# A change to a kernel

A Trainium2 kernel in raw Bass. Each change is traced through the code before it is run; then its result is given, and at the end why.

## The inputs

From the reference program:

~~~python
kernel_name = 'mk_gps_d1_gnn_r16_1ee476'
~~~

The reference program's inputs, by name, type and shape:

~~~text
x: float32 [625, 512]
src: int32 [10000]
dst: int32 [10000]
edge_type_2: int32 [10000]
L0_gnn_basis1: float32 [30, 512, 512]
L0_gnn_att1: float32 [2, 30]
L0_gnn_gate_w1: float32 [2, 512, 1]
L0_gnn_root1: float32 [512, 512]
L0_gnn_bias1: float32 [512]
L0_gnn_basis2: float32 [30, 512, 512]
L0_gnn_att2: float32 [2, 30]
L0_gnn_gate_w2: float32 [2, 512, 1]
L0_gnn_root2: float32 [512, 512]
L0_gnn_bias2: float32 [512]
L0_mix_w: float32 [256, 512]
L0_mix_Wkqv: float32 [512, 1536]
L0_mix_bkqv: float32 [1536]
L0_mix_Wo: float32 [512, 512]
L0_mix_bo: float32 [512]
L0_mix_W1: float32 [512, 512]
L0_mix_b1: float32 [512]
L0_mix_W2: float32 [512, 512]
L0_mix_b2: float32 [512]
L0_mix_g1: float32 [512]
L0_mix_be1: float32 [512]
L0_mix_g2: float32 [512]
L0_mix_be2: float32 [512]
L0_ffn_Wr_sp: float32 [512, 8]
L0_ffn_br_sp: float32 [8]
L0_ffn_Wr_fq: float32 [512, 8]
L0_ffn_br_fq: float32 [8]
L0_ffn_Ws1: float32 [512, 128]
L0_ffn_bs1: float32 [128]
L0_ffn_Ws2: float32 [128, 512]
L0_ffn_bs2: float32 [512]
L0_ffn_W1_sp: float32 [8, 512, 128]
L0_ffn_b1_sp: float32 [8, 128]
L0_ffn_W2_sp: float32 [8, 128, 512]
L0_ffn_b2_sp: float32 [8, 512]
L0_ffn_W1_fq: float32 [8, 512, 128]
L0_ffn_b1_fq: float32 [8, 128]
L0_ffn_W2_fq: float32 [8, 128, 512]
L0_ffn_b2_fq: float32 [8, 512]
~~~

## The kernel

This version passes the check below. Parts that the changes do not touch are left out, as marked.

~~~python
from contextlib import ExitStack
import concourse.bass as bass
from concourse import mybir
F32, F32R, F16 = mybir.dt.float32, mybir.dt.float32r, mybir.dt.float16
I32, I16 = mybir.dt.int32, mybir.dt.int16
ALU, ACT, AX = mybir.AluOpType, mybir.ActivationFunctionType, mybir.AxisListType
RMAX = bass.bass_isa.ReduceOp.max
NODES, D = 625, 512
NT, TP = 5, 125
NPAD, HALF = 628, 314
KT = D // 128
EDGES, TE = 10000, 125
ET = EDGES // TE
TB, GROUPS = 4, ET // 4
CW = 626
CB = CW // 2
REL_KEY = 1000
EXACT = 4096
REL, BASES = 2, 30
GB = 8
NG = (BASES + GB - 1) // GB
QI = 16
CHUNKS = D // QI // 4
PARTS = 2 * CHUNKS * NG
WIDE = 6 * NG
M = 256
E, FF = 8, 128
BANK = 512
def gnn_mix_ffn(nc, x, src, dst, edge_type, basis1, att1, gate_w1, root1, bias1, basis2, att2, gate_w2,
# ... lines 30 to 32 left out
    with ExitStack() as ctx:
        def sem(name):
            return ctx.enter_context(nc.semaphore(name))
        top = [16512]
        def region(size):
            at = top[0]
            top[0] += -(-size // 32) * 32
            assert top[0] <= 229344, top[0]
            return at
        def place(name, shape, dtype, at):
            return nc.alloc_sbuf_tensor_at(name, shape, dtype, offset=-(-at // 32) * 32)
        def own(name, shape, dtype=F32):
            n = {F32: 4, F32R: 4, I32: 4, F16: 2, I16: 2}[dtype]
            for s in shape[1:]:
                n *= s
            return place(name, shape, dtype, region(n))
        ident = own("ident", [128, 128])
        colv = own("colv", [128, 45])
# ... lines 51 to 135 left out
        kq_hi = place("kq_hi", [128, KT, NPAD], F32R, r_u)
        kq_lo = place("kq_lo", [128, KT, NPAD], F32R, r_u + KB628)
# ... lines 138 to 187 left out
        XR = 3
# ... lines 189 to 198 left out
        ps = ctx.enter_context(nc.psum_tensor("ps", [128, 8, BANK], F32))
        rel_dram = [nc.dram_tensor(f"rel_dram{l}", (KT, REL, CHUNKS, QI, D), F32, kind="Internal").ap()
                    for l in range(2)]
        route_dram = nc.dram_tensor("route_dram", (2 * E, NPAD), F32, kind="Internal").ap()
# ... lines 203 to 235 left out
        kq_mm, kq_hi_done, sq_ready, kq_ready, sq_summed, xd_mm, xd_ready = (
            sem("kq_mm"), sem("kq_hi_done"), sem("sq_ready"), sem("kq_ready"), sem("sq_summed"), sem("xd_mm"), sem("xd_ready"))
        feat_mm, feat_exp, feat_ready, qp_t, qpt_ready = (
            sem("feat_mm"), sem("feat_exp"), sem("feat_ready"), sem("qp_t"), sem("qpt_ready"))
# ... lines 240 to 254 left out
        NX = 2 * E + 1
        HIDDEN = [(0, 0), (1, 0), (0, 1), (1, 1)] + [(e, h) for e in range(2, NX) for h in range(2)]
        HID_AT = {eh: n for n, eh in enumerate(HIDDEN)}
        HB = 6
# ... lines 259 to 262 left out
        LOADED = {"k": 0, "q": 1, "v": 2, "Wo": 3, "W1": 4, "W2": 5, "root1": 6, "root2": 7}
        ORDER = ["k", "q", "v", "Wo", "W1", "W2", "rel1_0", "root1", "rel1_1", "rel2_0", "root2", "rel2_1"]
        PIECE = {name: n for n, name in enumerate(ORDER)}
        SPLIT_OF_LOAD = [PIECE[name] for name in LOADED]
        def piece(name):
            s = PIECE[name]
            return s, piece_hi[s % 2 if s else 2], piece_lo[s % 2 if s else 2]
# ... lines 270 to 278 left out
        BACK = [(0, 1), (1, 4), (4, 8), (8, 16)]
        C_G1, C_BE1, C_G2, C_BE2, C_BK, C_B1, C_EXP = 0, 4, 8, 12, 16, 24, 28
        AGG = [0, 1, 2, 5, 6]
        UB = [7, 4, 3]
        LB = [7, 4]
        def u_bank(i):
            return LB[i % 2] if i < 2 * NT else (3, 4, 7)[(i - 2 * NT) % 3]
        COUNT_BANK = [[0, 1], [2, 7]]
        def basis_turn(i):
            if i < WIDE:
                return i % 8, i // 8 + 1
            return i % 4, (WIDE - 1 - i % 4) // 8 + 1 + (i - WIDE) // 4 + 1
        def rel_bank(ch):
            return 3 + ch % 2 if ch < 2 * CHUNKS - 2 else 3
# ... lines 293 to 295 left out
            def load_part(i):
                ch, g = divmod(i, NG)
                nb = min(GB, BASES - g * GB)
                slot, _ = basis_turn(i)
                if i >= WIDE:
                    sp.wait_ge(basis_used, i - 4 + 1)
                elif i >= 8:
                    sp.wait_ge(basis_used, i - 8 + 1)
                sp.dma_start(ring[slot][0:nb * QI, :], basis_rows[ch // CHUNKS][ch % CHUNKS, g * GB:g * GB + nb]
                             ).then_inc(basis_in[slot], 16)
            def store_chunk(ch):
                sp.wait_ge(rel_evac, ch + 1)
                sp.dma_start(rel_dram[ch // CHUNKS][:, :, ch % CHUNKS].rearrange("t r q n -> (t r) q n"),
                             stag[:, ch % 2, :]).then_inc(rel_out[ch % 2], 16)
            def read_relations(l):
                for s in rel_out:
                    sp.wait_ge(s, 16 * (CHUNKS // 2) * (l + 1))
                if l == 0:
                    sp.wait_ge(piece_used, PIECE["k"] + 1)
                else:
                    sp.wait_ge(split_done, PIECE["rel1_1"] + 1)
                for t in range(KT):
                    sp.dma_start(w_raw[:, t, :, :], rel_dram[l][t].rearrange("r c q n -> (c q) r n")
                                 ).then_inc(rel_back[t], 16)
            def load_piece(name):
                n = LOADED[name]
                if n >= 2:
                    sp.wait_ge(split_done, SPLIT_OF_LOAD[n - 2] + 1)
                for s in piece_src[name]:
                    sp.dma_start(piece_raw[n % 2][:, :, :], s).then_inc(raw_in[n % 2], 16)
# ... lines 326 to 372 left out
            def load_expert(e):
                if e == 0:
                    sp.wait_ge(split_done, PIECE["root2"] + 1)
                if e >= XR:
                    sp.wait_ge(ex_split, e - XR + 1)
                sp.dma_start(ex_raw[:, e % XR, 0, :].rearrange("p (t f) -> p t f", t=KT),
                             ex_w1[e].rearrange("(p t) f -> p t f", p=128)).then_inc(ex_in[e % XR], 16)
                sp.dma_start(ex_raw[:, e % XR, 1, :], ex_w2[e]).then_inc(ex_in[e % XR], 16)
# ... lines 381 to 400 left out
        def _(pool):
            n = [0]
            def own_step(ins):
                ins.then_inc(pool_own, 1)
                n[0] += 1
                pool.wait_ge(pool_own, n[0])
# ... lines 407 to 437 left out
            def power(k, t):
                pool.wait_ge(var_ready, k)
                pool.tensor_tensor(rstd[:, t:t + 1], veps[:, t:t + 1], neg_half_pow[:, t:t + 1], ALU.pow).then_inc(rstd_ready, 1)
# ... lines 441 to 467 left out
            for t in range(NT):
                pool.wait_ge(xt_hi_done, t + 1)
                pool.tensor_tensor(xt_lo[:, :, t * TP:(t + 1) * TP], xt_tmp[t % 2][:], xt_hi[:, :, t * TP:(t + 1) * TP].bitcast(F32),
                                   ALU.subtract).then_inc(xt_ready, 1)
            pool.wait_ge(count_ready, NT)
            pool.partition_all_reduce(count_max[:], count_acc[:], TP, RMAX).then_inc(count_bound, 1)
# ... lines 474 to 479 left out
            for t in range(NT):
                pool.wait_ge(yn_ready, t + 1)
                pool.tensor_tensor(y[:, t, :], y[:, t, :], bias_row[0:TP, 4, :], ALU.add).then_inc(y_plus_b, 1)
            split("W2")
            split("rel1_0")
# ... lines 485 to 487 left out
            for t in range(NT):
                pool.wait_ge(xm_ready, t + 1)
                pool.tensor_tensor(y[:, t, :], y[:, t, :], x_again[:, t, :], ALU.add).then_inc(xm_plus_x, 1)
            split("rel2_0")
            split("root2")
# ... lines 493 to 498 left out
            own_step(pool.tensor_copy(router_hi[:], router_raw[:]))
            pool.tensor_tensor(router_lo[:], router_raw[:], router_hi[:].bitcast(F32), ALU.subtract).then_inc(router_w_ready, 1)
            def split_expert(e):
                pool.wait_ge(ex_hi_done, e + 1)
                raw, hi, lo = ex_raw[:, e % XR], ex_hi[:, e % 4], ex_lo[:, e % 4]
                pool.tensor_tensor(lo, raw, hi.bitcast(F32), ALU.subtract).then_inc(ex_split, 1)
            split_expert(0)
            split_expert(1)
# ... lines 507 to 517 left out
            own_step(pool.tensor_copy(route_hi[:], route_t[:]))
            pool.tensor_tensor(route_lo[:], route_t[:], route_hi[:].bitcast(F32), ALU.subtract).then_inc(route_split, 1)
            for e in range(4, NX):
                split_expert(e)
                t = e - 5
                if 0 <= t < NT:
                    pool.wait_ge(x1n_ready, t + 1)
                    pool.tensor_tensor(x1[:, t, :], x1[:, t, :], bias_row[0:TP, 5, :], ALU.add).then_inc(x1_plus_b, 1)
        @block.vector
        def _(dve):
            n = [0]
            def own_step(ins):
                ins.then_inc(dve_own, 1)
                n[0] += 1
                dve.wait_ge(dve_own, n[0])
            def stats(source, t):
                own_step(dve.bn_stats(bn[:, t, :], source))
                own_step(dve.bn_aggr(stat[:, t, :], bn[:, t, :]))
            def add_eps(t):
                dve.tensor_scalar(veps[:, t:t + 1], stat[:, t, 1:2], 1e-5, None, ALU.add).then_inc(var_ready, 1)
            def normalise(target, source, t):
                return dve.tensor_scalar(target, source, stat[:, t, 0:1], rstd[:, t:t + 1], ALU.subtract, ALU.mult)
# ... lines 540 to 547 left out
            own_step(dve.tensor_scalar(key_r[:], edge_f[:, 2, :], 0.0, float(REL_KEY), ALU.not_equal, ALU.mult))
            dve.tensor_tensor(key_r[:], key_r[:], edge_f[:, 1, :], ALU.add).then_inc(key_ready, 1)
            dve.tensor_reduce(mnmx[:, 0:1], edge_f[:, 1, :], AX.X, ALU.min).then_inc(dve_own, 1)
            n[0] += 1
# ... lines 552 to 560 left out
            for j in range(NT):
                dve.tensor_scalar(key_m[:, j], keys[:, 1], float(-TP * j), None, ALU.add).then_inc(dve_own, 1)
                n[0] += 1
            dve.wait_ge(dve_own, n[0])
            dve.wait_ge(ident_ready, 1)
            dve.tensor_reduce(sel_q[:], ident[:].rearrange("p (b q) -> p q b", b=GB), AX.X, ALU.add).then_inc(dve_own, 1)
            n[0] += 1
            sel_q_made = n[0]
            dve.wait_ge(bound_max, 1)
            own_step(dve.tensor_scalar(range_f[:, 1, :], bound_all[0:1, 1, :], 1.0, None, ALU.max))
            own_step(dve.tensor_scalar(range_f[:, 0, :], bound_all[0:1, 0, :], -1.0, float(GROUPS), ALU.mult, ALU.add))
            own_step(dve.tensor_scalar(bound_all[0:1, 0, :], range_f[:, 1, :], -1.0, None, ALU.add))
            own_step(dve.tensor_tensor(range_f[:, 0, :], range_f[:, 0, :], bound_all[0:1, 0, :], ALU.min))
            own_step(dve.tensor_tensor(range_f[:, 2, :], range_f[:, 1, :], range_f[:, 0, :], ALU.subtract))
            dve.tensor_copy(range_i[:], range_f[:]).then_inc(range_ready, 1)
            dve.wait_ge(range_ready, 1)
            turn = dve.alloc_register("turn")
            dve.reg_mov(turn, 0)
            for j in range(NT):
# ... lines 580 to 592 left out
                if j == 0:
# ... lines 594 to 596 left out
                    dve.tensor_tensor(a, att_col[:].rearrange("p l g r -> p (l g r)").unsqueeze(2).to_broadcast([128, 2 * NG * REL, QI]),
                                      sel_q[:].unsqueeze(1).to_broadcast([128, 2 * NG * REL, QI]), ALU.mult).then_inc(sel_ready, 1)
                    dve.wait_ge(gate_w_hi, 1)
                    gate_ps = ps[:, 5, 64:64 + 2 * KT * REL]
                    dve.tensor_tensor(gate_lo[:].rearrange("p l t r -> p (l t r)"), gate_ps,
                                      gate_hi[:].rearrange("p l t r -> p (l t r)").bitcast(F32), ALU.subtract).then_inc(gate_w_ready, 1)
                if j == 2:
                    for c in range(2):
                        dve.wait_ge(wt_hi_done, c + 1)
                        dve.tensor_tensor(wt_lo[:, 2 * c:2 * c + 2, :], ps[:, 5 + c, :].rearrange("p (t m) -> p t m", t=2),
                                          wt_hi[:, 2 * c:2 * c + 2, :].bitcast(F32), ALU.subtract).then_inc(wt_ready, 1)
            def halves(b):
                return ps[:, b:b + 2, 0:HALF]
            def in_halves(ap):
                return ap.rearrange("p (h m) -> p h m", h=2)
            def project(z):
                for c in range(KT):
                    i = KT * z + c
                    if z and c == 0:
                        dve.wait_ge(ksum_mm, 1)
                        dve.tensor_copy(ksum[:], ps[0:TP, 2, M:2 * M]).then_inc(ksum_ready, 1)
                    if c:
                        dve.wait_ge(sq_ready, i + 1)
                        if c >= 2:
                            dve.wait_ge(sq_summed, (KT - 1) * z + c - 1)
                        dve.tensor_tensor(sq_sum[:], sq_sum[:], square[:], ALU.add).then_inc(sq_summed, 1)
                    dve.wait_ge(kq_hi_done, i + 1)
                    dve.scalar_tensor_tensor(out=in_halves(kq_lo[:, c, :]), in0=halves((0, 5)[c % 2]),
                                             scalar=colv[:, C_BK + i:C_BK + i + 1],
                                             in1=in_halves(kq_hi[:, c, :]).bitcast(F32),
                                             op0=ALU.add, op1=ALU.subtract).then_inc(kq_ready, 1)
                dve.wait_ge(xd_mm, z + 1)
                dve.tensor_copy(xd[:], ps[0:TP, 2, 0:NT]).then_inc(xd_ready, 1)
                for t in range(NT):
                    i = NT * z + t
                    dve.wait_ge(feat_exp, i + 1)
                    if z == 0:
                        dve.tensor_scalar(kp[:, t, :], feat[:, i % 2, :], 1.0 / 16, None, ALU.mult).then_inc(feat_ready, 1)
                    else:
                        dve.tensor_scalar(feat[:, i % 2, :], feat[:, i % 2, :], 1.0 / 16, None, ALU.mult).then_inc(feat_ready, 1)
                        dve.wait_ge(feat_ready, i + 1)
                        if t == 0:
                            dve.wait_ge(ksum_ready, 1)
                        dve.tensor_tensor(qk[:], feat[:, i % 2, :], ksum[:], ALU.mult).then_inc(d_part, 1)
                        dve.wait_ge(d_part, t + 1)
                        own_step(dve.tensor_reduce(d_sum[:, t:t + 1], qk[:], AX.X, ALU.add))
                        if t == 0:
                            own_step(dve.memset(qpt[:, :, NODES:NPAD], 0.0))
                        dve.wait_ge(qp_t, t + 1)
                        dve.tensor_copy(qpt[:, :, t * TP:(t + 1) * TP],
                                        ps[:, (0, 1)[t % 2], 0:2 * TP].rearrange("p (c m) -> p c m", c=2)).then_inc(qpt_ready, 1)
            project(0)
# ... lines 649 to 653 left out
            for t in range(NT):
                dve.wait_ge(v_mm, t + 1)
                dve.wait_ge(smalls_in, 16 * 6)
                dve.tensor_tensor(v[:, t, :], ps[0:TP, (6, 5)[t % 2], :], bias_row[0:TP, 2, :], ALU.add).then_inc(v_ready, 1)
            dve.wait_ge(v_ready, NT)
            dve.wait_ge(feat_mm, 2 * NT)
            for t in range(NT):
                dve.tensor_tensor(y[:, t, :], v[:, t, :], bias_row[0:TP, 3, :], ALU.add).then_inc(dve_own, 1)
                n[0] += 1
            dve.wait_ge(qp_hi_done, 1)
            dve.tensor_tensor(qp_lo, qpt[:], qp_hi.bitcast(F32), ALU.subtract).then_inc(qp_ready, 1)
            dve.wait_ge(kv_mm, 1)
            dve.wait_ge(kv_hi_done, 1)
            dve.tensor_tensor(kvt_lo[:].rearrange("p (b c) m -> p b (c m)", b=2), ps[:, 0:2, :],
                              kvt_hi[:].rearrange("p (b c) m -> p b (c m)", b=2).bitcast(F32), ALU.subtract).then_inc(kv_ready, 1)
            own_step(dve.tensor_scalar(rec[:], d_sum[:], 1e-8, None, ALU.add))
            own_step(dve.reciprocal(rec[:], rec[:]))
            dve.wait_ge(kvw_hi_done, 1)
            dve.tensor_tensor(kvw_lo[:], ps[:, 5:7, :], kvw_hi[:].bitcast(F32), ALU.subtract).then_inc(kvw_ready, 1)
            dve.wait_ge(dve_own, n[0])
            def normalise_y(t):
                dve.wait_ge(rstd_ready, 2 + t + 1)
                if t >= 2:
                    dve.wait_ge(h2_t, t - 1)
                normalise(yn[:, t % 2, :], y[:, t, :], t).then_inc(yn_ready, 1)
# ... lines 679 to 688 left out
            for t in range(NT):
                dve.wait_ge(h2_hi_done, t + 1)
                dve.tensor_tensor(h2t_lo[:, :, t * TP:(t + 1) * TP], h2_tmp[t % 2][:], h2t_hi[:, :, t * TP:(t + 1) * TP].bitcast(F32),
                                  ALU.subtract).then_inc(h2t_ready, 1)
                if t == 1:
                    normalise_y(4)
            for c in range(KT):
                dve.wait_ge(act_done, c + 1)
                own_step(dve.tensor_copy(act_hi[:, c, :], act_tmp[:, c % 2, :]))
                dve.tensor_tensor(act_lo[:, c, :], act_tmp[:, c % 2, :], act_hi[:, c, :].bitcast(F32), ALU.subtract).then_inc(act_ready, 1)
            def rest_of_transposed(i, t):
                dve.wait_ge(hT_hi, i + 1)
                dve.tensor_tensor(ht_lo[:, :, t * TP:(t + 1) * TP], ps[:, LB[t % 2], 0:KT * TP].rearrange("p (t m) -> p t m", t=KT),
                                  ht_hi[:, :, t * TP:(t + 1) * TP].bitcast(F32), ALU.subtract).then_inc(hT_ready, 1)
            for t in range(NT):
                dve.wait_ge(w2_mm, t + 1)
                dve.wait_ge(y_plus_b, t + 1)
                dve.tensor_tensor(y[:, t, :], ps[0:TP, AGG[t], :], y[:, t, :], ALU.add).then_inc(xm_ready, 1)
                rest_of_transposed(t, t)
            many = dve.value_load(many_i[0:1, 0:1], min_val=0, max_val=1)
            def messages(l):
                dve.wait_ge(gates_ready, l + 1)
                for r in range(REL):
                    a = 2 * l + r
                    for t in range(NT):
                        i = a * NT + t
                        dve.wait_ge(u_hi_done, i + 1)
                        dve.scalar_tensor_tensor(out=u_lo[l][:, t, :], in0=ps[0:TP, u_bank(i), :], scalar=gates[:, t, r:r + 1],
                                                 in1=u_hi[l][:, t, :].bitcast(F32), op0=ALU.mult, op1=ALU.subtract).then_inc(u_ready, 1)
                    with dve.If(many):
                        dve.wait_ge(cf_ready, (a + 1) * NT)
# ... lines 720 to 724 left out
            for t in range(NT):
                dve.wait_ge(agg_done, t + 1)
                if t >= 2:
                    dve.wait_ge(hT_t, NT + t - 1)
                dve.tensor_tensor(row_tmp[:, t % 2, :], ps[0:TP, AGG[t], :], bias_row[0:TP, 0, :], ALU.add).then_inc(h_added, 1)
                if t >= 2:
                    rest_of_transposed(NT + t - 2, t - 2)
# ... lines 732 to 734 left out
            def x1_of(t):
                dve.wait_ge(agg_done, NT + t + 1)
                dve.wait_ge(xm_plus_x, t + 1)
                if t == 0:
                    dve.wait_ge(split_done, PIECE["rel2_1"] + 1)
                own_step(dve.tensor_tensor(x1[:, t, :], ps[0:TP, AGG[t], :], y[:, t, :], ALU.add))
                stats(x1[:, t, :], t)
                add_eps(t)
            def x1_rest(t):
                dve.wait_ge(x1_hi_done, t + 1)
                dve.tensor_tensor(x1t_lo[:, :, t * TP:(t + 1) * TP], ps[:, AGG[t], 0:KT * TP].rearrange("p (t m) -> p t m", t=KT),
                                  x1t_hi[:, :, t * TP:(t + 1) * TP].bitcast(F32), ALU.subtract).then_inc(x1t_ready, 1)
            for t in range(NT + 3):
                if t < NT:
# ... lines 749 to 752 left out
            def gate_hidden(e, h):
# ... lines 754 to 767 left out
                own_step(dve.tensor_copy(hi, source))
                dve.tensor_tensor(lo, source, hi.bitcast(F32), ALU.subtract).then_inc(hg_ready, 1)
                hidden_done[0] += 1
            gate_hidden(0, 0)
# ... lines 772 to 774 left out
            def over(ap):
                return ap.rearrange("p t b -> p (t b)").unsqueeze(2).to_broadcast([TP, 2 * NT, E])
            def flat(a):
                return a[:].rearrange("p t b e -> p (t b) e")
            own_step(dve.tensor_reduce(lmax[:].rearrange("p t b -> p (t b)"), lg, AX.X, ALU.max))
            dve.tensor_tensor(flat(shifted), lg, over(lmax[:]), ALU.subtract).then_inc(shift_ready, 1)
            own_step(dve.tensor_tensor(flat(score), lg, over(lmax[:]), ALU.is_equal))
            own_step(dve.tensor_tensor(flat(score), flat(score), flat(rank), ALU.mult))
# ... lines 783 to 796 left out
            for t in range(NT):
                dve.wait_ge(ffn_mm, t + 1)
                dve.wait_ge(x1_plus_b, t + 1)
                if t >= 2:
                    dve.wait_ge(stored[t % 2], 16 * (t // 2))
                dve.tensor_tensor(final[:, t % 2, :], ps[0:TP, AGG[t], :], x1[:, t, :], ALU.add).then_inc(final_ready, 1)
        @block.scalar
        def _(act):
            def halves(b):
                return ps[:, b:b + 2, 0:HALF]
            def in_halves(ap):
                return ap.rearrange("p (h m) -> p h m", h=2)
            def evac_relation(ch):
                act.wait_ge(rel_sum, ch + 1)
                if ch >= 2:
                    act.wait_ge(rel_out[ch % 2], 16 * (ch // 2))
                act.activation(stag[:, ch % 2, :], ps[:, rel_bank(ch), :], ACT.Copy).then_inc(rel_evac, 1)
# ... lines 814 to 823 left out
            act.activation(att_col[n_all:128, :, 0:NG - 1, :].rearrange("p l g r -> p l (g r)"),
                           ps[n_all:128, 5, 96:96 + 2 * NG * REL].rearrange("p (l g) -> p l g", l=2)[:, :, 0:(NG - 1) * REL],
                           ACT.Copy).then_inc(att_col_ready, 1)
            act.activation(colv[:], ps[:, 5, 0:45], ACT.Copy).then_inc(cols_ready, 1)
            act.activation(gate_hi[:].rearrange("p l t r -> p (l t r)"), ps[:, 5, 64:64 + 2 * KT * REL], ACT.Copy).then_inc(gate_w_hi, 1)
            def layer_norm(k, source, target, ready):
# ... lines 830 to 838 left out
                for t in range(NT):
                    act.activation(target[:, t, :], source[:, t, :], ACT.Identity, bias=shift[:, k, t:t + 1],
                                   scale=rstd_x[:, k, t:t + 1]).then_inc(ready, 1)
            def read_counts(j):
                act.wait_ge(count_mm, j + 1)
                for r in range(REL):
                    for h in range(2):
                        i = (j * REL + r) * 2 + h
                        last = act.activation(counts[:, j, r * CW + h * CB:r * CW + (h + 1) * CB], ps[0:TP, COUNT_BANK[r][h], 0:CB],
                                              ACT.Copy, accum_out=count_acc[:, i:i + 1])
                last.then_inc(count_ready, 1)
            def scaled(target, bank, column_g, column_b):
                for c in range(KT):
                    last = act.activation(target[:, c, :], ps[:, bank, c * TP:(c + 1) * TP], ACT.Identity,
                                          bias=colv[:, column_b + c:column_b + c + 1], scale=colv[:, column_g + c:column_g + c + 1])
                return last
            def scale_xt(t):
                act.wait_ge(xt_t, t + 1)
                if t >= 2:
                    act.wait_ge(xt_ready, t - 1)
                if t == 0:
                    act.wait_ge(cols_ready, 1)
                scaled(xt_tmp[t % 2], 5 + t % 2, C_G1, C_BE1).then_inc(xt_scaled, 1)
                act.wait_ge(xt_scaled, t + 1)
                act.activation(xt_hi[:, :, t * TP:(t + 1) * TP], xt_tmp[t % 2][:], ACT.Copy).then_inc(xt_hi_done, 1)
# ... lines 864 to 871 left out
                act.wait_ge(wt_t, c + 1)
                act.activation(wt_hi[:, 2 * c:2 * c + 2, :], ps[:, 5 + c, :].rearrange("p (t m) -> p t m", t=2),
                               ACT.Copy).then_inc(wt_hi_done, 1)
            evac_relation(1)
            read_counts(2)
            evac_relation(2)
            for t in range(2):
                scale_xt(t)
            read_counts(3)
            scale_xt(2)
            scale_xt(3)
            evac_relation(3)
            read_counts(4)
            scale_xt(4)
            evac_relation(4)
            evac_relation(5)
            def project(z):
                for c in range(KT):
                    i = KT * z + c
                    bias = colv[:, C_BK + i:C_BK + i + 1]
                    act.wait_ge(kq_mm, i + 1)
                    if c == 0:
                        target = sq_sum
                        if z:
                            act.wait_ge(xd_mm, 1)
                    else:
                        target = square
                        if z or c >= 2:
                            act.wait_ge(sq_summed, (KT - 1) * z + c - 1)
                    act.activation(in_halves(target[:]), halves((0, 5)[c % 2]), ACT.Square, bias=bias).then_inc(sq_ready, 1)
                    if z and c == 0:
                        act.wait_ge(feat_mm, NT)
                    act.activation(in_halves(kq_hi[:, c, :]), halves((0, 5)[c % 2]), ACT.Identity, bias=bias).then_inc(kq_hi_done, 1)
                evac_relation(6 + z)
                act.wait_ge(xd_ready, z + 1)
                for t in range(NT):
                    i = NT * z + t
                    act.wait_ge(feat_mm, i + 1)
                    if i >= 2:
                        if i >= NT + 2:
                            act.wait_ge(qp_t, i - NT - 1)
                            act.wait_ge(d_part, i - NT - 1)
                        else:
                            act.wait_ge(feat_ready, i - 1)
                    act.activation(feat[:, i % 2, :], ps[0:TP, (5, 6)[t % 2], 0:M], ACT.Exp, bias=xd[:, t:t + 1]).then_inc(feat_exp, 1)
            project(0)
            project(1)
            evac_relation(8)
            evac_relation(9)
            act.wait_ge(v_mm, NT)
            act.wait_ge(qpt_ready, NT)
            act.activation(qp_hi, qpt[:], ACT.Copy).then_inc(qp_hi_done, 1)
            act.wait_ge(kv_mm, 1)
            act.activation(kvt_hi[:].rearrange("p (b c) m -> p b (c m)", b=2), ps[:, 0:2, :], ACT.Copy).then_inc(kv_hi_done, 1)
# ... lines 926 to 939 left out
            for c in range(KT):
                act.wait_ge(act_mm, c + 1)
                if c >= 2:
                    act.wait_ge(act_ready, c - 1)
                act.activation(in_halves(act_tmp[:, c % 2, :]), halves((0, 5)[c % 2]), ACT.Gelu,
                               bias=colv[:, C_B1 + c:C_B1 + c + 1]).then_inc(act_done, 1)
            evac_relation(13)
            def split_transposed(i, t):
                act.wait_ge(hT_t, i + 1)
                act.activation(ht_hi[:, :, t * TP:(t + 1) * TP], ps[:, LB[t % 2], 0:KT * TP].rearrange("p (t m) -> p t m", t=KT),
                               ACT.Copy).then_inc(hT_hi, 1)
# ... lines 951 to 954 left out
            def messages(l):
                act.wait_ge(gate_mm, l + 1)
                act.activation(in_halves(gate_row[:]), ps[0:REL, 0:2, 0:HALF], ACT.Sigmoid).then_inc(gate_row_ready, 1)
                act.wait_ge(gate_t, l + 1)
                act.activation(gates[:].rearrange("p t r -> p (t r)"), ps[0:TP, 2, 0:NT * REL], ACT.Copy).then_inc(gates_ready, 1)
# ... lines 960 to 983 left out
            def expert_hi(e):
                act.wait_ge(ex_in[e % XR], 32 * (e // XR + 1))
                if e < 4:
                    act.wait_ge(piece_used, len(ORDER))
                else:
                    act.wait_ge(ex_used, e - 3)
                act.activation(ex_hi[:, e % 4], ex_raw[:, e % XR], ACT.Copy).then_inc(ex_hi_done, 1)
            def normalise_x1(t):
                act.wait_ge(x1_shift_ready, t + 1)
                if t >= 2:
                    act.wait_ge(x1_t, t - 1)
                act.activation(x1n[:, t % 2, :], x1[:, t, :], ACT.Identity, bias=x1_shift[:, t:t + 1],
                               scale=rstd[:, t:t + 1]).then_inc(x1n_ready, 1)
            def split_x1t(t):
                act.wait_ge(x1_t, t + 1)
                if t == 0:
                    act.wait_ge(u_mm, 4 * NT)
                act.activation(x1t_hi[:, :, t * TP:(t + 1) * TP], ps[:, AGG[t], 0:KT * TP].rearrange("p (t m) -> p t m", t=KT),
                               ACT.Copy).then_inc(x1_hi_done, 1)
            def gelu(n_th):
                e, _ = HIDDEN[n_th]
                act.wait_ge(hid_mm, n_th + 1)
                if n_th >= HB:
                    before_e, before_h = HIDDEN[n_th - HB]
                    act.wait_ge(hg_ready, 2 * before_e + before_h + 1)
                act.activation(hid[:, n_th % HB, :], ps[:, UB[n_th % 3], 0:HALF], ACT.Gelu,
                               bias=colv[:, C_EXP + e:C_EXP + e + 1]).then_inc(hid_ready, 1)
            for e in range(3):
                expert_hi(e)
# ... lines 1013 to 1035 left out
        def _(pe):
            def mm3(target, a_hi, a_lo, b_hi, b_lo, first, last, skip=False):
                pe.matmul(target, a_hi, b_hi, start=first, stop=False, skip_group_check=skip)
                pe.matmul(target, a_hi, b_lo, start=False, stop=False, skip_group_check=skip)
                return pe.matmul(target, a_lo, b_hi, start=False, stop=last, skip_group_check=skip)
            part = [0]
            def relation_parts(count):
                for i in range(part[0], part[0] + count):
                    ch, g = divmod(i, NG)
                    nb = min(GB, BASES - g * GB)
                    slot, turn_ = basis_turn(i)
                    pe.wait_ge(basis_in[slot], 16 * turn_)
                    if g == 0 and ch >= 2:
                        pe.wait_ge(rel_evac, ch - 1 if ch < 2 * CHUNKS - 1 else ch)
                    for c in range(4):
                        last = pe.matmul(ps[32 * c:32 * c + 32, rel_bank(ch), :],
                                         sel_att[0:nb * QI, ch // CHUNKS, g].rearrange("p r q -> p (r q)"),
                                         ring[slot][0:nb * QI, c * D:(c + 1) * D], start=(g == 0), stop=(g == NG - 1))
                    last.then_inc(basis_used, 1)
                    if g == NG - 1:
                        pe.wait_ge(basis_used, i + 1)
                        pe.sem_inc(rel_sum, 1)
                part[0] += count
# ... lines 1059 to 1078 left out
            def turn_xt(t):
                pe.wait_ge(xn2_ready, t + 1)
                if t >= 2:
                    pe.wait_ge(xt_scaled, t - 1)
                else:
                    pe.wait_ge(wt_ready, t + 1)
                for c in range(KT):
                    last = pe.transpose(ps[:, 5 + t % 2, c * TP:(c + 1) * TP], xn2[:, t, c * 128:(c + 1) * 128], ident[0:TP, 0:TP])
                last.then_inc(xt_t, 1)
# ... lines 1088 to 1092 left out
            for j in range(NT):
# ... lines 1094 to 1126 left out
                if j == 3:
                    turn_xt(2)
                    relation_parts(2)
                    turn_xt(3)
                    relation_parts(3)
                elif j == 4:
                    turn_xt(4)
                    relation_parts(NG + 1)
                else:
                    relation_parts(NG + (j > 0))
                    if j == 2:
                        turn_xt(0)
                        turn_xt(1)
            def project(z):
                s, p_hi, p_lo = piece("kq"[z])
                pe.wait_ge(split_done, s + 1)
                pe.wait_ge(xt_ready, NT)
                pe.wait_ge(consts_ready, 7)
                for c in range(KT):
                    i = KT * z + c
                    b = (0, 5)[c % 2]
                    if c >= 2:
                        pe.wait_ge(kq_ready, i - 1)
                    elif z == 0:
                        pe.wait_ge(count_ready, NT)
                        pe.wait_ge(wt_ready, 2)
                        pe.wait_ge(xt_scaled, NT)
                    elif c == 0:
                        pe.wait_ge(kq_ready, KT)
                    else:
                        pe.wait_ge(feat_exp, NT)
                    for k in range(KT):
                        for h in range(2):
                            last = mm3(ps[:, b + h, 0:HALF], p_hi[:, k, c * 128:(c + 1) * 128],
                                       p_lo[:, k, c * 128:(c + 1) * 128], xt_hi[:, k, h * HALF:(h + 1) * HALF],
                                       xt_lo[:, k, h * HALF:(h + 1) * HALF], k == 0, k == KT - 1)
                    last.then_inc(kq_mm, 1)
                    if z and c == 0:
                        pe.wait_ge(feat_ready, NT)
                        pe.wait_ge(xd_ready, 1)
                        for t in range(NT):
                            last = pe.matmul(ps[0:TP, 2, M:2 * M], ones[0:TP, 0:TP], kp[:, t, :], start=(t == 0), stop=(t == NT - 1))
                        last.then_inc(ksum_mm, 1)
                    if c:
                        relation_parts(1)
                pe.wait_ge(kq_mm, KT * (z + 1))
                pe.sem_inc(piece_used, 1)
                relation_parts(1)
                pe.wait_ge(kq_ready, KT * (z + 1))
                for t in range(NT):
                    i = NT * z + t
                    if t >= 2:
                        pe.wait_ge(feat_exp, i - 1)
                    for k in range(KT):
                        last = mm3(ps[0:TP, (5, 6)[t % 2], 0:M], kq_hi[:, k, t * TP:(t + 1) * TP], kq_lo[:, k, t * TP:(t + 1) * TP],
                                   wt_hi[:, k, :], wt_lo[:, k, :], k == 0, k == KT - 1)
                    last.then_inc(feat_mm, 1)
                    if t == 0:
                        half_norms(z)
                    if t in ((1, 3), (0, 1, 2, 4))[z]:
                        relation_parts(1)
                    if z and t:
                        turn_features(t - 1)
            def half_norms(z):
                pe.wait_ge(sq_summed, (KT - 1) * (z + 1))
                if z:
                    pe.wait_ge(xd_ready, 1)
                    pe.wait_ge(ksum_ready, 1)
                for t in range(NT):
                    last = pe.matmul(ps[0:TP, 2, t:t + 1], sq_sum[:, t * TP:(t + 1) * TP], neg_half[:], start=(t == 0),
                                     stop=(t == NT - 1), skip_group_check=True)
                last.then_inc(xd_mm, 1)
            def turn_features(t):
                pe.wait_ge(feat_ready, NT + t + 1)
                if t >= 2:
                    pe.wait_ge(qpt_ready, t - 1)
                for m in range(2):
                    last = pe.transpose(ps[:, (0, 1)[t % 2], m * TP:(m + 1) * TP], feat[:, (NT + t) % 2, m * 128:(m + 1) * 128],
                                        ident[0:TP, 0:TP])
                last.then_inc(qp_t, 1)
# ... lines 1207 to 1211 left out
            for t in range(NT):
# ... lines 1213 to 1218 left out
                if t == 0:
                    turn_features(NT - 1)
                relation_parts(1)
            pe.wait_ge(v_mm, NT)
            pe.sem_inc(piece_used, 1)
# ... lines 1224 to 1227 left out
            for c in range(KT):
# ... lines 1229 to 1231 left out
                if c == 1:
                    relation_parts(1)
            last.then_inc(kv_mm, 1)
            relation_parts(2)
            s, p_hi, p_lo = piece("Wo")
            pe.wait_ge(split_done, s + 1)
            pe.wait_ge(kv_ready, 1)
            for m in range(2):
                for k in range(KT):
                    last = mm3(ps[:, 5 + m, :], kvt_hi[:, k, m * 128:(m + 1) * 128], kvt_lo[:, k, m * 128:(m + 1) * 128],
                               p_hi[:, k, :], p_lo[:, k, :], k == 0, k == KT - 1)
            last.then_inc(kvw_mm, 1)
            pe.wait_ge(kvw_mm, 1)
            pe.sem_inc(piece_used, 1)
            relation_parts(3)
            pe.wait_ge(kvw_ready, 1)
            pe.wait_ge(qp_ready, 1)
            for t in range(NT):
                for m in range(2):
                    last = mm3(ps[0:TP, AGG[t], :], qp_hi[:, m, t * TP:(t + 1) * TP], qp_lo[:, m, t * TP:(t + 1) * TP],
                               kvw_hi[:, m, :], kvw_lo[:, m, :], m == 0, m == 1)
                last.then_inc(wo_mm, 1)
                if t in (0, 2):
                    relation_parts(1)
            relation_parts(1)
            for t in range(NT):
                pe.wait_ge(yn_ready, t + 1)
                if t == 0:
                    pe.wait_ge(count_ready, NT)
                if t >= 2:
                    pe.wait_ge(h2_scaled, t - 1)
                for c in range(KT):
                    last = pe.transpose(ps[:, (7, 2)[t % 2], c * TP:(c + 1) * TP], yn[:, t % 2, c * 128:(c + 1) * 128], ident[0:TP, 0:TP])
                last.then_inc(h2_t, 1)
                relation_parts((0, 1, 0, 0, 1)[t])
            s, p_hi, p_lo = piece("W1")
            pe.wait_ge(split_done, s + 1)
            for c, h in ((0, 0), (1, 0), (0, 1), (1, 1), (2, 0), (2, 1), (3, 0), (3, 1)):
                if c >= 2:
                    pe.wait_ge(act_done, c - 1)
                pe.wait_ge(h2t_ready, (3, NT)[h])
                for k in range(KT):
                    last = mm3(ps[:, (0, 5)[c % 2] + h, 0:HALF], p_hi[:, k, c * 128:(c + 1) * 128],
                               p_lo[:, k, c * 128:(c + 1) * 128], h2t_hi[:, k, h * HALF:(h + 1) * HALF],
                               h2t_lo[:, k, h * HALF:(h + 1) * HALF], k == 0, k == KT - 1)
                if h:
                    last.then_inc(act_mm, 1)
                    relation_parts((1, 1, 1, 0)[c])
            pe.wait_ge(act_mm, KT)
            pe.sem_inc(piece_used, 1)
            def turn_layer_input(t, rows):
                for c in range(KT):
                    last = pe.transpose(ps[:, LB[t % 2], c * TP:(c + 1) * TP], rows.rearrange("p (i t) -> p t i", t=KT)[:, c],
                                        ident[0:TP, 0:TP])
                last.then_inc(hT_t, 1)
            def turn_xn(t):
                if t >= 2:
                    pe.wait_ge(hT_ready, t - 1)
                elif t == 0:
                    pe.wait_ge(xn_ready, NT)
                    pe.wait_ge(h2_scaled, NT)
                else:
                    pe.wait_ge(rel_evac, 2 * CHUNKS - 2)
                turn_layer_input(t, xn[:, t, :])
            turn_xn(0)
            relation_parts(1)
            s, p_hi, p_lo = piece("W2")
            pe.wait_ge(split_done, s + 1)
            pe.wait_ge(act_ready, KT)
            for t in range(NT):
# ... lines 1302 to 1305 left out
                if t + 1 < NT:
                    turn_xn(t + 1)
                relation_parts(1)
            pe.wait_ge(w2_mm, NT)
            pe.sem_inc(piece_used, 1)
            many = pe.alloc_register("many")
            def layer(l):
                def messages_tile(r, t, p_hi, p_lo):
                    i = (2 * l + r) * NT + t
                    if l == 0 and i >= 2:
                        pe.wait_ge(u_ready, i - 1)
                    if l == 1 and i >= 2 * NT + 3:
                        pe.wait_ge(u_ready, i - 2)
                    for c in range(KT):
                        last = mm3(ps[0:TP, u_bank(i), :], ht_hi[:, c, t * TP:(t + 1) * TP], ht_lo[:, c, t * TP:(t + 1) * TP],
                                   p_hi[:, c, :], p_lo[:, c, :], c == 0, c == KT - 1)
                    last.then_inc(u_mm, 1)
                if l == 0:
                    relation_parts(PARTS - part[0])
                    pe.wait_ge(xm_ready, 3)
                else:
# ... lines 1327 to 1344 left out
                def turn_gates():
                    pe.wait_ge(gate_row_ready, l + 1)
                    for t in range(NT):
                        last = pe.transpose(ps[0:TP, 2, t * REL:(t + 1) * REL], gate_row[:, t * TP:(t + 1) * TP], ident[0:REL, 0:REL])
                    last.then_inc(gate_t, 1)
# ... lines 1350 to 1370 left out
                    def apply_counts(t, tiles, close):
                        last = None
                        for m in tiles:
                            for u in (u_hi[l], u_lo[l]):
                                last = pe.matmul(ps[0:TP, AGG[t], :], cf[:, m, t * TP:(t + 1) * TP], u[:, m, :], start=False,
                                                 stop=close and m == NT - 1 and u is u_lo[l])
                        return last
# ... lines 1378 to 1406 left out
            def turn_h(t):
                pe.wait_ge(h_relu, t + 1)
                if t >= 2:
                    pe.wait_ge(hT_ready, NT + t - 1)
                turn_layer_input(t, row_tmp[:, t % 2, :])
            def turn_x1(t):
                pe.wait_ge(x1n_ready, t + 1)
                for c in range(KT):
                    last = pe.transpose(ps[:, AGG[t], c * TP:(c + 1) * TP], x1n[:, t % 2, :].rearrange("p (f t) -> p t f", t=KT)[:, c],
                                        ident[0:TP, 0:TP])
                last.then_inc(x1_t, 1)
# ... lines 1418 to 1420 left out
            def router(h):
                pe.wait_ge(router_w_ready, 1)
                pe.wait_ge(x1t_ready, (3, NT)[h])
                for c in range(KT):
                    last = mm3(ps[0:2 * E, h, 0:HALF], router_hi[:, c, :], router_lo[:, c, :], x1t_hi[:, c, h * HALF:(h + 1) * HALF],
                               x1t_lo[:, c, h * HALF:(h + 1) * HALF], c == 0, c == KT - 1)
                return last
            def hidden(n_th):
                e, h = HIDDEN[n_th]
                pe.wait_ge(ex_split, e + 1)
                if n_th >= 3:
                    pe.wait_ge(hid_ready, n_th - 2)
                else:
                    pe.wait_ge(u_ready, 4 * NT)
                for k in range(KT):
                    last = mm3(ps[:, UB[n_th % 3], 0:HALF], ex_hi[:, e % 4, 0, k * FF:(k + 1) * FF], ex_lo[:, e % 4, 0, k * FF:(k + 1) * FF],
                               x1t_hi[:, k, h * HALF:(h + 1) * HALF], x1t_lo[:, k, h * HALF:(h + 1) * HALF], k == 0, k == KT - 1)
                last.then_inc(hid_mm, 1)
# ... lines 1439 to 1472 left out
_INS = ['x', 'src', 'dst', 'edge_type_2', 'L0_gnn_basis1', 'L0_gnn_att1', 'L0_gnn_gate_w1', 'L0_gnn_root1',
# ... lines 1474 to 1479 left out
_OUTS = [((NODES, D), 'float32')]
def kernel(**inputs):
# ... lines 1482 to 1487 left out
    for name in _INS:
        a = _np.ascontiguousarray(inputs[name])
        arrays[f"in_{name}_dram"] = a
        args.append(nc.dram_tensor(f"in_{name}_dram", a.shape, _mybir.dt.from_np(a.dtype), kind="ExternalInput").ap())
    for i, (shape, dtype) in enumerate(_OUTS):
        dt = _mybir.dt.from_np(_np.dtype(dtype))
        args.append(nc.dram_tensor(f"out_{i}_dram", shape, dt, kind="ExternalOutput").ap())
# ... lines 1495 to 1498 left out
~~~

## The check

Each version is built for the chip and then run in the instruction-level simulator with its race detector on. The run must end, and the outputs must be finite and agree with the reference within bounds. A version can fail by a data race, a semaphore race, a deadlock, NaN or inf, wrong values, a read of memory that it has not written, or a refusal by the build. The simulator fills memory that was never written with NaN and refuses most reads of bytes that still belong to an earlier tile.

## Change 1, to the kernel above

~~~diff
--- before.py
+++ after.py
@@ -615,16 +615,16 @@
                     if z and c == 0:
                         dve.wait_ge(ksum_mm, 1)
                         dve.tensor_copy(ksum[:], ps[0:TP, 2, M:2 * M]).then_inc(ksum_ready, 1)
+                    dve.wait_ge(kq_hi_done, i + 1)
+                    dve.scalar_tensor_tensor(out=in_halves(kq_lo[:, c, :]), in0=halves((0, 5)[c % 2]),
+                                             scalar=colv[:, C_BK + i:C_BK + i + 1],
+                                             in1=in_halves(kq_hi[:, c, :]).bitcast(F32),
+                                             op0=ALU.add, op1=ALU.subtract).then_inc(kq_ready, 1)
                     if c:
                         dve.wait_ge(sq_ready, i + 1)
                         if c >= 2:
                             dve.wait_ge(sq_summed, (KT - 1) * z + c - 1)
                         dve.tensor_tensor(sq_sum[:], sq_sum[:], square[:], ALU.add).then_inc(sq_summed, 1)
-                    dve.wait_ge(kq_hi_done, i + 1)
-                    dve.scalar_tensor_tensor(out=in_halves(kq_lo[:, c, :]), in0=halves((0, 5)[c % 2]),
-                                             scalar=colv[:, C_BK + i:C_BK + i + 1],
-                                             in1=in_halves(kq_hi[:, c, :]).bitcast(F32),
-                                             op0=ALU.add, op1=ALU.subtract).then_inc(kq_ready, 1)
                 dve.wait_ge(xd_mm, z + 1)
                 dve.tensor_copy(xd[:], ps[0:TP, 2, 0:NT]).then_inc(xd_ready, 1)
                 for t in range(NT):
@@ -890,6 +890,9 @@
                     i = KT * z + c
                     bias = colv[:, C_BK + i:C_BK + i + 1]
                     act.wait_ge(kq_mm, i + 1)
+                    if z and c == 0:
+                        act.wait_ge(feat_mm, NT)
+                    act.activation(in_halves(kq_hi[:, c, :]), halves((0, 5)[c % 2]), ACT.Identity, bias=bias).then_inc(kq_hi_done, 1)
                     if c == 0:
                         target = sq_sum
                         if z:
@@ -899,9 +902,6 @@
                         if z or c >= 2:
                             act.wait_ge(sq_summed, (KT - 1) * z + c - 1)
                     act.activation(in_halves(target[:]), halves((0, 5)[c % 2]), ACT.Square, bias=bias).then_inc(sq_ready, 1)
-                    if z and c == 0:
-                        act.wait_ge(feat_mm, NT)
-                    act.activation(in_halves(kq_hi[:, c, :]), halves((0, 5)[c % 2]), ACT.Identity, bias=bias).then_inc(kq_hi_done, 1)
                 evac_relation(6 + z)
                 act.wait_ge(xd_ready, z + 1)
                 for t in range(NT):
@@ -1147,6 +1147,7 @@
                     b = (0, 5)[c % 2]
                     if c >= 2:
                         pe.wait_ge(kq_ready, i - 1)
+                        pe.wait_ge(sq_ready, i - 1)
                     elif z == 0:
                         pe.wait_ge(count_ready, NT)
                         pe.wait_ge(wt_ready, 2)
@@ -1173,6 +1174,7 @@
                 pe.sem_inc(piece_used, 1)
                 relation_parts(1)
                 pe.wait_ge(kq_ready, KT * (z + 1))
+                pe.wait_ge(sq_ready, KT * (z + 1))
                 for t in range(NT):
                     i = NT * z + t
                     if t >= 2:
~~~

### Trace

1. Hunks in order.
- DVE `project`: the `kq_lo` subtraction (PSUM pair 0,1 or 5,6, wait `kq_hi_done`, increment `kq_ready`) moves ahead of the `sq_sum` addition (`sq_ready`, `sq_summed`).
- ACT `project`, added part: the Identity into `kq_hi`, with its `feat_mm` wait, moves ahead of the Square.
- ACT `project`, removed part: the same lines leave their place after the Square.
- PE `project`, c >= 2: adds `pe.wait_ge(sq_ready, i - 1)`.
- PE before the feature loop: adds `pe.wait_ge(sq_ready, KT * (z + 1))`.

2. Could the new orders deadlock? For z=0, i=0, `kq_mm` 1 releases Identity (`kq_hi_done` 1), then Square (`sq_ready` 1); DVE gives `kq_ready` 1. PE i=2 needs `kq_ready` 1 and `sq_ready` 1. Square i=2 needs `sq_summed` 1, which the DVE gives after `sq_ready` 2. Nothing circles. At i=3 PE needs 2 and 2, and before features 4 and 4, all reachable.

3. For z=1, i=4, ACT waits `kq_mm` 5 and `feat_mm` 5, then runs Identity; Square waits `xd_mm` 1. The DVE waits `ksum_mm` 1, which PE issues after `kq_mm` 5, `feat_ready` 5 and `xd_ready` 1. Square i=5 needs `sq_summed` 3, reached in z=0. PE i=6 needs 5 and 5, i=7 needs 6 and 6. No wait depends on its own successor.

4. SBUF hazards: is `square` overwritten early? Square i=2 waits `sq_summed` 1, i=3 waits 2, i=5 waits 3, i=7 waits 5. Each is the preceding addition, so `square` is safe. `sq_sum` in z=1 is overwritten only after `xd_mm` 1, when the half norms have read it. The additions keep `sq_ready` i+1 and the `sq_summed` wait for c >= 2. All these closures hold.

5. Are `kq_hi` and `kq_lo` of z=0 overwritten while feature matmuls read them? Identity i=4 still follows `act.wait_ge(feat_mm, NT)`, and the DVE waits `kq_hi_done` 5 before writing `kq_lo`. The data dependency and the reuse are both closed. The operands themselves are unchanged: one PSUM input for the DVE instruction, and SBUF outputs.

6. Can PE overwrite a pair while Square still reads it? Bank 0,1 at i=2 requires `sq_ready` 1; bank 5,6 at i=3 requires 2. Features on 5,6 require `sq_ready` 4 (later 8). z=1 c=0 is behind those waits and `kq_ready` 4. The added waits close PE writes against Square.

7. What orders Square against the DVE's PSUM read? In the kernel before the change, ACT ran Square and then Identity, and only Identity increments `kq_hi_done`, so the DVE read started after both ACT reads. Now i=0 reads: ACT Identity of `ps[:, 0:2, 0:314]`, increment `kq_hi_done` to 1, then ACT Square of `ps[:, 0:2, 0:314]`. The DVE waits only `kq_hi_done` 1, then `in0=halves(0)` reads the same banks 0 and 1 on all 128 partitions.

8. Does any other wait separate them? Before Square i=0 in z=0 there is none; the DVE waits `sq_ready` only after its subtraction, at c=1. Square and subtraction become ready together, each streaming 628 columns per partition. At i=1 the same holds on banks 5,6: Square has no `sq_summed` wait and the DVE waits `kq_hi_done` 2. At i=2 Square waits `sq_summed` 1, which does not cover the subtraction of i=2. At i=7 `sq_summed` 5 likewise says nothing about subtraction i=7. Every trip leaves the pair unordered.

9. Are two reads harmless? The Trainium skill, "PSUM — Partial Sum Buffer", says ScalarE read with VectorE read on one bank and quadrant raises `PSUM_COLLISION`, on every measured execute, and that colliding readers mostly get wrong data. Both engines cover all four quadrants here. The data are identical and no byte is written, so a detector concerned only with bytes would see nothing; under the chip's bank rule this is a conflict.

10. Weighing: waits for PE, SBUF reuse and progress all close. The one remaining fault is ACT Square against DVE `scalar_tensor_tensor` on banks 0,1 at i=0, with both released together by Identity's completion. It is met in the first trip of `project(0)` and repeats through i=7. The forecast is a PSUM bank conflict; the uncertainty is whether a read beside a read is reported by the check.

Verdict before the run: it fails with a data race (chance of passing: 30 in 100).

### Result

The version failed with a data race.

~~~text
PsumBankConflict: PSUM bank conflict (core 0): DVE READ(ps) and the earlier Activation READ(ps) both use PSUM bank 0, partitions 0-31, and nothing orders them: the earlier instruction is Activation instruction #91 and engine DVE is only synchronized with Activation instructions through #90.
Prior Instruction I-2392 : ACT Activation out=[dt.float32@sq_sum_145_set:[[628, 128], [1, 628]]] in=[dt.float32@ps_set:[[4096, 128], [512, 2], [1, 314]], dt.float32@colv_50_set+16:[[45, 128], [1, 1]], 1, 0] func=ActivationFunctionType.Square  update:S[sq_ready]++1
Current Instruction I-1595 : DVE TensorScalarPtr wait:S[kq_hi_done]>=1 out=[dt.float32r@kq_lo_135_set:[[2512, 128], [1, 628]]] in=[dt.float32@ps_set:[[4096, 128], [512, 2], [1, 314]], dt.float32@colv_50_set+16:[[45, 128], [1, 1]], dt.float32@kq_hi_134_set:[[2512, 128], [1, 628]]] op0=AluOpType.add reverse0=False op1=AluOpType.subtract reverse1=False apply_transpose=False is_tensor_scalar_addr=False is_scalar_tensor_tensor=True is_tensor_tensor_scan=False negate_second_output=False  update:S[kq_ready]++1
~~~

## Trying a fix

Steps 7 and 8 found this fault. The message's Activation instruction #91 is the Square that increments `sq_ready`; `kq_hi_done>=1` synchronizes the DVE only through #90, the Identity. Both reads use bank 0, partitions 0-31. The subtraction has to wait for `sq_ready` too, on every trip.

~~~diff
--- before.py
+++ after.py
@@ -617,4 +617,5 @@
                         dve.tensor_copy(ksum[:], ps[0:TP, 2, M:2 * M]).then_inc(ksum_ready, 1)
                     dve.wait_ge(kq_hi_done, i + 1)
+                    dve.wait_ge(sq_ready, i + 1)
                     dve.scalar_tensor_tensor(out=in_halves(kq_lo[:, c, :]), in0=halves((0, 5)[c % 2]),
                                              scalar=colv[:, C_BK + i:C_BK + i + 1],
~~~

The wait for `sq_ready` i + 1 puts each subtraction after the Square of its trip, on both bank pairs and for z = 0 and 1. Square needs at most the preceding addition or `xd_mm` 1, neither of which depends on this subtraction, so no cycle arises. Identity stays before Square and subtraction before addition. The remaining risk is a consumer in left-out lines that relied on `kq_ready` implying the addition; none is printed. Chance of passing: 92 in 100.

The patched version passed the check.

The run confirms that the added wait cures the fault, in the simulator only, since the patched version was not run on a chip. It gives up the overlap of the subtraction with Square. The inner `sq_ready` wait and PE's two added ones are now redundant. "Square needs at most the preceding addition or `xd_mm` 1" is too narrow: Square also needs `kq_mm` and, at i=4, `feat_mm` 5 through Identity; neither depends on this subtraction.

## Why change 1 failed

The rule that decides the case is in the Trainium skill's PSUM page: two engines on one bank and quadrant must be ordered, reads against reads included. Before the change Identity came after Square, and ScalarE is a strict FIFO by the same page, so the wait on `kq_hi_done` covered both reads. A chip would be harmed wherever the two reads overlap in time.

The trace in hindsight. The forecast was right; steps 7 and 8 decided it. Recounted, the `kq_ready`, `sq_ready` and `sq_summed` values in steps 2 to 6 hold (`sq_summed` 1, 2, 3 and 5 for i=2, 3, 5 and 7).

The result settles the doubt left open in steps 9 and 10: the checker does report a read beside a read. The failing run names only the first pair, at i=0, so it does not itself confirm i=1 to i=7. The patched version orders the pair on all eight trips at once, so its pass does not show them apart either.

To carry over. When two reads of one PSUM bank on an engine are swapped, check which of them carries the semaphore that releases another engine's access to that bank. An increment on the earlier read does not cover the later one, and two reads of one bank and quadrant by different engines conflict when nothing orders them.
